# A change to a kernel

A Trainium2 kernel in Tile for eight cores. Each change is traced through the code before it is run; then its result is given, and at the end why.

## The inputs

From the reference program:

~~~python
kernel_name = 'mk_xattn_ffn_d1_seqx_r8_f20e63'
~~~

The reference program's inputs, by name, type and shape, before any split over the cores:

~~~text
x: bfloat16 [16, 128, 256]
fside_S2_0: bfloat16 [128]
ctx_2048: bfloat16 [16, 128, 256]
L0_xattn_k: bfloat16 [16, 256]
L0_ffn_w_gate: bfloat16 [256, 8]
L0_ffn_w1: bfloat16 [8, 256, 512]
L0_ffn_w3: bfloat16 [8, 256, 512]
L0_ffn_w2: bfloat16 [8, 512, 256]
~~~

## The kernel

This version passes the check below.

~~~python
import numpy as np
import ml_dtypes
from concourse import mybir
import concourse.bass as bass
from concourse.libnrt import PhysicalAddress, logical_to_physical_core_id
from concourse.kernels.custom_comms.operand import get_peer_info
F32 = mybir.dt.float32
BF = mybir.dt.bfloat16
ALU = mybir.AluOpType
AF = mybir.ActivationFunctionType
CORES = ("core_a", "core_b", "hbm")
EPS = 1e-5
C = 64
LIMIT_BITS = 0x42800000
def input_shard_spec():
    return {
        "x": (None, CORES, None),
        "ctx_2048": (None, CORES, None),
        "fside_S2_0": (CORES,),
        "L0_xattn_k": (CORES, None),
    }
def phys_of(arm, q):
    lg = arm.logical - arm.logical % 8 + q
    return PhysicalAddress.from_phys(logical_to_physical_core_id(lg, arm.node_id_4), node_id=arm.node_id_4)
def const_table():
    t = np.zeros((128, 128 * 4 + 64 + 8), np.float32)
    p = np.arange(128)[:, None]
    m = np.arange(128)[None, :]
    t[:, 0:128] = p == m
    t[:, 128:256] = p + m == 127
    t[:, 256:384] = (p % 16) == (m % 16)
    t[:, 384:512] = p <= m
    t[:, 512:576] = np.arange(1, 65)[None, :]
    t[:, 576:584] = -2e-7 * np.arange(8)[None, :]
    return t.astype(ml_dtypes.bfloat16)
def kernel(tc, ins, outs):
    nc = tc.nc
    x, ctx, kk, bias = ins["x"], ins["ctx_2048"], ins["L0_xattn_k"], ins["fside_S2_0"]
    wg, w1, w3, w2 = ins["L0_ffn_w_gate"], ins["L0_ffn_w1"], ins["L0_ffn_w3"], ins["L0_ffn_w2"]
    out = outs[0]
    V = nc.vector
    ctab = nc.inline_tensor(const_table())
    zero = nc.inline_tensor(np.zeros((2, 128), ml_dtypes.bfloat16))
    with (
        tc.sbuf_pool(name="const", bufs=1) as cp,
        tc.sbuf_pool(name="work", bufs=2) as wp,
        tc.tile_pool(name="dr", bufs=1, space=bass.MemoryType.DRAM) as dp,
        tc.psum_pool(name="pbig", bufs=4) as pbig,
        tc.psum_pool(name="pt", bufs=2) as pt,
        tc.psum_pool(name="pacc", bufs=1) as pacc,
    ):
        pad = dp.tile([2, 384], BF, name="pad")
        ct = cp.tile([128, 584], BF, name="ct")
        sk = cp.tile([128, 2], BF, name="sk")
        wgs = cp.tile([128, 2, 8], BF, name="wgs")
        xs = [cp.tile([128, 256], BF, name="xs%d" % h) for h in range(2)]
        cs = [cp.tile([128, 256], BF, name="cs%d" % h) for h in range(2)]
        def rows(t, h):
            return t[:, h * 8:(h + 1) * 8, :].rearrange("b i l -> i b l")
        nc.scalar.dma_start(out=pad[:, 128:384], in_=kk[:, :])
        nc.sync.dma_start(out=xs[0][:], in_=rows(x, 0))
        nc.gpsimd.dma_start(out=pad[:, 0:128], in_=zero[:, :])
        nc.sync.dma_start(out=cs[0][:], in_=rows(ctx, 0))
        nc.gpsimd.dma_start(out=ct[:, 0:256], in_=ctab[:, 0:256])
        nc.sync.dma_start(out=xs[1][:], in_=rows(x, 1))
        nc.sync.dma_start(out=cs[1][:], in_=rows(ctx, 1))
        w1s = [cp.tile([128, 2, 2, 512], BF, name="w1s%d" % q) for q in range(4)]
        for h in range(2):
            nc.gpsimd.dma_start(out=sk[:, h:h + 1], in_=bias[h * 8:h * 8 + 8].unsqueeze(1).unsqueeze(2).to_broadcast([8, 16, 1]))
        nc.gpsimd.dma_start(out=ct[:, 256:584], in_=ctab[:, 256:584])
        nc.gpsimd.dma_start(out=wgs[:], in_=wg[:, :].rearrange("(k p) e -> p k e", p=128))
        nc.scalar.preload_act_table_set("natural_log_exp_and_others")
        warm = cp.tile([128, 512], BF, name="warm")
        V.memset(warm[:].bitcast(mybir.dt.uint32), 0)
        epsb = cp.tile([128, 1], F32, name="epsb")
        V.memset(epsb[:], EPS)
        ones = cp.tile([128, 128], BF, name="ones")
        V.memset(ones[:], 1.0 / 256)
        rcv = [cp.tile([128, 8, 256], BF, name="rcv%d" % h) for h in range(2)]
        V.memset(rcv[0][:].bitcast(mybir.dt.uint32), 0)
        V.memset(rcv[1][:, 0:4, :].bitcast(mybir.dt.uint32), 0)
        nc.scalar.copy(rcv[1][:, 4:8, :].rearrange("p c l -> p (c l)").bitcast(F32).rearrange("p (a n) -> p a n", a=2), warm[:].bitcast(F32).unsqueeze(1).to_broadcast([128, 2, 256]))
        with tc.collective(replica_groups=[list(range(8))], shared_outs=[rcv[0][:], rcv[1][:]], sems=2) as cc, tc.manual_schedule():
            body(tc, nc, cp, wp, dp, pbig, pt, pacc, rcv, cc, ctab, pad, ct, sk, wgs, xs, cs, warm, epsb, ones,
                 w1s, w1, w3, w2, out)
def body(tc, nc, cp, wp, dp, pbig, pt, pacc, rcv, cc, ctab, pad, ct, sk, wgs, xs, cs, warm, epsb, ones, w1s, w1, w3, w2, out):
    V, S, T, G, D = nc.vector, nc.scalar, nc.tensor, nc.gpsimd, nc.sync
    gt = [cp.tile([128, 256], BF, name="gt%d" % h) for h in range(2)]
    gn = [cp.tile([128, 256], BF, name="gn%d" % h) for h in range(2)]
    w3s = [cp.tile([128, 2, 2, 512], BF, name="w3s%d" % q) for q in range(4)]
    w2s = [cp.tile([128, 2, 4, 256], BF, name="w2s%d" % q) for q in range(4)]
    def load_w(q):
        D.dma_start(out=w1s[q][:], in_=w1[2 * q:2 * q + 2].rearrange("e (k p) i -> p e k i", p=128))
        D.dma_start(out=w3s[q][:], in_=w3[2 * q:2 * q + 2].rearrange("e (k p) i -> p e k i", p=128))
        D.dma_start(out=w2s[q][:], in_=w2[2 * q:2 * q + 2].rearrange("e (k p) i -> p e k i", p=128))
    for h in range(2):
        p0 = pad[:]
        D.dma_start(out=gt[h][:], in_=bass.AP(p0.tensor, p0.offset + h * 384 + 1, [[1, 128], [1, 256]]))
    for q in range(4):
        load_w(q)
    ident = ct[:, 0:128]
    flipm = ct[:, 128:256]
    bmask = ct[:, 256:384]
    tri = ct[:, 384:512]
    iota1 = ct[:, 512:576]
    tie = ct[:, 576:584]
    skf = cp.tile([128, 2], F32, name="skf")
    mh = [cp.tile([128, 128], BF, name="mh%d" % h) for h in range(2)]
    acc = [pacc.tile([128, 512], F32, name="acc%d" % h) for h in range(2)]
    res = [cp.tile([128, 256], F32, name="res%d" % h) for h in range(2)]
    xn = [cp.tile([128, 256], BF, name="xn%d" % h) for h in range(2)]
    P = [[cp.tile([128, 2, C], BF, name="P%d%d" % (h, q)) for q in range(4)] for h in range(2)]
    PTs = [cp.tile([128, 4, 128], BF, name="PTs%d" % h) for h in range(2)]
    wgh = cp.tile([128, 2, 2, 8], BF, name="wgh")
    z = [dict(), dict()]
    def warmup(n, w=512):
        wt = pbig.tile([128, 512], F32, name="wt", tag="big")
        for i in range(n):
            T.matmul(wt[:, 0:w], warm[:, 0:128], warm[:, 0:w], start=True, stop=True)
    def ln_stats(h):
        st = wp.tile([128, 6], F32, name="st")
        mv = wp.tile([128, 2], F32, name="mv")
        rs = wp.tile([128, 1], F32, name="rs")
        V.bn_stats(st[:], xs[h][:])
        z[h].update(st=st, mv=mv, rs=rs)
    def ln_rs(h):
        st, mv, rs = z[h]["st"], z[h]["mv"], z[h]["rs"]
        V.bn_aggr(mv[:], st[:])
        S.activation(rs[:], mv[:, 1:2], AF.Ln, bias=epsb[:])
        S.activation(rs[:], rs[:], AF.Exp, scale=-0.5)
    def ln_apply(h, E=V):
        v = cp.tile([128, 256], BF, name="v%d" % h)
        E.tensor_scalar(out=v[:], in0=xs[h][:], scalar1=z[h]["mv"][:, 0:1], scalar2=z[h]["rs"][:, 0:1], op0=ALU.subtract, op1=ALU.mult)
        z[h]["v"] = v
    def trans(h, src, name, evac):
        tp = pt.tile([128, 2, 128], BF, name="tp", tag="t")
        for s in range(2):
            T.transpose(tp[:, s, :], src[:, s * 128:(s + 1) * 128], ident)
        o = cp.tile([128, 2, 128], BF, name="%s%d" % (name, h))
        evac(o[:], tp[:])
        z[h][name] = o
    def toeplitz(h, evac):
        gp = pt.tile([128, 256], F32, name="gp", tag="t")
        T.matmul(gp[:], flipm, gt[h][:], start=True, stop=True)
        evac(gn[h][:], gp[:])
    def gate_mean():
        gm = acc[1][:, 256:264]
        for s in range(2):
            T.matmul(gm, ones[:], wgs[:, s, :], start=s == 0, stop=s == 1)
        z[0]["gm"] = gm
    def gate_prep():
        wf = wp.tile([128, 2, 8], F32, name="wf")
        V.tensor_tensor(out=wf[:], in0=wgs[:], in1=z[0]["gm"].unsqueeze(1).to_broadcast([128, 2, 8]), op=ALU.subtract)
        G.tensor_scalar(out=wf[:], in0=wf[:], scalar1=1.0 / 30.0, scalar2=None, op0=ALU.mult)
        G.tensor_copy(wgh[:, 0], wf[:])
        G.tensor_tensor(out=wgh[:, 1], in0=wf[:], in1=wgh[:, 0], op=ALU.subtract)
    def kvm(h, s, E=V):
        kv = cp.tile([128, 8, 8, 16], BF, name="kv%d%d" % (h, s))
        E.tensor_tensor(
            out=kv[:],
            in0=z[h]["vT"][:, s, :].rearrange("p (i b) -> p i b", i=8).unsqueeze(2).to_broadcast([128, 8, 8, 16]),
            in1=z[h]["cT"][:, s, :].rearrange("p (j b) -> p j b", j=8).unsqueeze(1).to_broadcast([128, 8, 8, 16]),
            op=ALU.mult)
        z[h]["kv%d" % s] = kv
    def vxm(h, E=G):
        vx = wp.tile([128, 256], BF, name="vx")
        E.tensor_tensor(out=vx[:], in0=z[h]["v"][:], in1=cs[h][:], op=ALU.mult)
        z[h]["vx"] = vx
    def upm(h):
        up = pt.tile([128, 256], F32, name="up", tag="t")
        T.matmul(up[:], mh[h][:], z[h]["vx"][:], start=True, stop=True)
        z[h]["up"] = up
    def pum(h):
        pu = wp.tile([128, 256], BF, name="pu")
        V.tensor_tensor(out=pu[:], in0=z[h]["up"][:], in1=cs[h][:], op=ALU.mult)
        z[h]["pu"] = pu
    def resid(h):
        T.matmul(acc[h][:, 0:256], ident, xs[h][:], start=True, stop=False)
    def skipsum(h):
        T.matmul(acc[h][:, 0:256], ident, z[h]["pu"][:], start=False, stop=False)
    def conv(h, s, c):
        y = pbig.tile([128, 4, 8, 16], F32, name="y", tag="big")
        def sl(t):
            return z[h]["kv%d" % t][:, 4 * c:4 * c + 4].rearrange("p i j b -> p (i j b)")
        yo = y[:].rearrange("p i j b -> p (i j b)")
        if s == 0:
            T.matmul(yo, gn[h][:, 0:128], sl(0), start=True, stop=True)
        else:
            T.matmul(yo, gn[h][:, 128:256], sl(0), start=True, stop=False)
            T.matmul(yo, gn[h][:, 0:128], sl(1), start=False, stop=True)
        z[h]["y%d%d" % (s, c)] = y
    def ycopy(h, s, c):
        yb = wp.tile([128, 4, 8, 16], BF, name="yb", bufs=4)
        S.copy(yb[:], z[h]["y%d%d" % (s, c)][:])
        z[h]["y%d%d" % (s, c)] = yb
    def prod(h, s, c):
        src = z[h]["y%d%d" % (s, c)]
        pr = wp.tile([128, 4, 8, 16], BF, name="pr", bufs=4)
        V.tensor_tensor(
            out=pr[:], in0=src[:],
            in1=z[h]["cT"][:, s, c * 64:(c + 1) * 64].rearrange("p (i b) -> p i b", i=4).unsqueeze(2).to_broadcast([128, 4, 8, 16]),
            op=ALU.mult)
        z[h]["pr%d%d" % (s, c)] = pr
    def isum(h, s, c, last=False):
        pr = z[h]["pr%d%d" % (s, c)]
        for i in range(4):
            T.matmul(acc[h][:, s * 128:(s + 1) * 128], pr[:, i].rearrange("p j b -> p (j b)"), ident, start=False, stop=last and i == 3)
    def r_sb(h):
        sb = wp.tile([128, 256], BF, name="sb")
        S.copy(sb[:], acc[h][:, 0:256])
        z[h]["sb"] = sb
    def r_res(h):
        S.copy(res[h][:], acc[h][:, 0:256])
    def r_stats(h):
        sb = z[h]["sb"]
        st = wp.tile([128, 6], F32, name="st2")
        mv = wp.tile([128, 2], F32, name="mv2")
        V.bn_stats(st[:], sb[:])
        z[h].update(mv2=mv, st2=st)
    def r_aggr(h):
        V.bn_aggr(z[h]["mv2"][:], z[h]["st2"][:])
    def r_trans(h, evac=S.copy):
        trans(h, z[h]["sb"], "sT", evac)
    def r_logits(h):
        lg = acc[h][:, 256:264]
        for s in range(2):
            for u in range(2):
                T.matmul(lg, z[h]["sT"][:, s, :], wgh[:, u, s, :], start=s == 0 and u == 0, stop=s == 1 and u == 1)
        z[h]["lg"] = lg
    def r_pick(h, fill=()):
        fill = list(fill)
        def gap():
            if fill:
                fill.pop(0)()
        mv, lg = z[h]["mv2"], z[h]["lg"]
        I32 = mybir.dt.int32
        ve, nv, y0, a1, y1, a2, y2 = [wp.tile([128, 1], F32, name="nw%d" % i) for i in range(7)]
        nr, m8 = [wp.tile([128, 8], F32, name="rt%d" % i) for i in range(2)]
        mask = wp.tile([128, 8], BF, name="mask")
        V.tensor_scalar(out=ve[:], in0=mv[:, 1:2], scalar1=EPS, scalar2=None, op0=ALU.add)
        V.tensor_scalar(out=nv[:], in0=mv[:, 1:2], scalar1=EPS, scalar2=-0.5, op0=ALU.add, op1=ALU.mult)
        V.tensor_scalar(out=y0[:].bitcast(I32), in0=ve[:].bitcast(I32), scalar1=-0.5, scalar2=float(0x5F3759DF), op0=ALU.mult, op1=ALU.add)
        V.scalar_tensor_tensor(out=a1[:], in0=y0[:], scalar=nv[:, 0:1], in1=y0[:], op0=ALU.mult, op1=ALU.mult)
        V.scalar_tensor_tensor(out=nr[:], in0=lg, scalar=y0[:, 0:1], in1=tie, op0=ALU.mult, op1=ALU.add)
        V.scalar_tensor_tensor(out=y1[:], in0=a1[:], scalar=1.5008909, in1=y0[:], op0=ALU.add, op1=ALU.mult)
        gap()
        V.max(m8[:], nr[:])
        V.scalar_tensor_tensor(out=a2[:], in0=y1[:], scalar=nv[:, 0:1], in1=y1[:], op0=ALU.mult, op1=ALU.mult)
        V.tensor_scalar(out=mask[:], in0=nr[:], scalar1=m8[:, 1:2], scalar2=None, op0=ALU.is_ge)
        gap()
        V.scalar_tensor_tensor(out=y2[:], in0=a2[:], scalar=1.5000006, in1=y1[:], op0=ALU.add, op1=ALU.mult)
        gap()
        z[h].update(mask=mask, rs2=y2)
    def r_xn(h):
        V.tensor_scalar(out=xn[h][:], in0=z[h]["sb"][:], scalar1=z[h]["mv2"][:, 0:1], scalar2=z[h]["rs2"][:, 0:1], op0=ALU.subtract, op1=ALU.mult)
    def r_cum(h):
        cum = acc[h][:, 264:272]
        T.matmul(cum, tri, z[h]["mask"][:], start=True, stop=True)
        z[h]["cum"] = cum
    def r_key(h):
        key = wp.tile([128, 8], BF, name="key")
        V.tensor_tensor(out=key[:], in0=z[h]["cum"], in1=z[h]["mask"][:], op=ALU.mult)
        z[h]["key"] = key
    def r_tanh(h):
        t = wp.tile([128, 8], F32, name="rt2")
        S.activation(t[:], z[h]["lg"], AF.Tanh, scale=z[h]["rs2"][:, 0:1])
        z[h]["t"] = t
    def r_P(h, q, E=V):
        E.tensor_tensor(
            out=P[h][q][:],
            in0=iota1.unsqueeze(1).to_broadcast([128, 2, C]),
            in1=z[h]["key"][:, 2 * q:2 * q + 2].unsqueeze(2).to_broadcast([128, 2, C]),
            op=ALU.is_equal)
    def r_w0(h):
        t = z[h]["t"]
        tm, d = [wp.tile([128, 8], F32, name="rw%d" % i) for i in range(2)]
        V.max(tm[:], t[:])
        G.tensor_scalar(out=d[:], in0=t[:], scalar1=tm[:, 0:1], scalar2=None, op0=ALU.subtract)
        z[h]["d"] = d
    def r_w1(h):
        th, den = [wp.tile([128, 8], F32, name="rv%d" % i) for i in range(2)]
        S.activation(th[:], z[h]["d"][:], AF.Tanh, scale=15.0)
        G.tensor_scalar(out=den[:], in0=th[:], scalar1=-1.0, scalar2=1.0, op0=ALU.mult, op1=ALU.add)
        z[h].update(th=th, den=den)
    def r_w2(h):
        th, den = z[h]["th"], z[h]["den"]
        ed = wp.tile([128, 8], F32, name="ed")
        ssum = wp.tile([128, 1], F32, name="ssum")
        z[h].update(ed=ed, ssum=ssum)
        return [
            lambda: V.reciprocal(den[:], den[:]),
            lambda: V.scalar_tensor_tensor(out=ed[:], in0=th[:], scalar=1.0, in1=den[:], op0=ALU.add, op1=ALU.mult, accum_out=ssum[:]),
            lambda: V.reciprocal(ssum[:], ssum[:]),
        ]
    def r_w3(h):
        ed, ssum = z[h]["ed"], z[h]["ssum"]
        w = wp.tile([128, 8], BF, name="w")
        z[h]["w"] = w
        G.tensor_scalar(out=w[:], in0=ed[:], scalar1=ssum[:, 0:1], scalar2=None, op0=ALU.mult)
        PW = [wp.tile([128, 2, C], BF, name="PW%d" % q) for q in range(4)]
        for q in range(4):
            G.tensor_tensor(out=PW[q][:], in0=P[h][q][:], in1=w[:, 2 * q:2 * q + 2].unsqueeze(2).to_broadcast([128, 2, C]), op=ALU.mult)
        z[h]["PW"] = PW
    def r_PT(h):
        ptp = pt.tile([128, 4, 128], BF, name="ptp", tag="t")
        for q in range(4):
            T.transpose(ptp[:, q, :], z[h]["PW"][q][:].rearrange("p e c -> p (e c)"), ident)
        V.tensor_copy(PTs[h][:], ptp[:])
    U = [(0, 0), (1, 0), (2, 0), (0, 1), (1, 1), (3, 0), (2, 1), (3, 1)]
    f = {}
    def gather(k):
        if k >= len(U):
            return
        q, h = U[k]
        xgp = pt.tile([128, 2, 128], F32, name="xgp", tag="t")
        for s in range(2):
            T.matmul(xgp[:, s, :], xn[h][:, s * 128:(s + 1) * 128], P[h][q][:].rearrange("p e c -> p (e c)"), start=True, stop=True)
        xg = wp.tile([128, 2, 128], BF, name="xg", bufs=3)
        S.copy(xg[:], xgp[:])
        f[k, "xg"] = xg
    def hid(k, mid=None):
        if k >= len(U):
            return
        q, h = U[k]
        xg = f[k, "xg"]
        h1 = pbig.tile([128, 2, 4, C], F32, name="h1", tag="big")
        h3 = pbig.tile([128, 2, 4, C], F32, name="h3", tag="big")
        sg = wp.tile([128, 2, 4, C], BF, name="sg")
        for hp, ws in ((h1, w1s[q]), (h3, w3s[q])):
            for e in range(2):
                for ib in range(4):
                    for s in range(2):
                        T.matmul(hp[:, e, ib, :], ws[:, e, s, ib * 128:(ib + 1) * 128], xg[:, s, e * C:(e + 1) * C], start=s == 0, stop=s == 1)
            if hp is h1:
                S.activation(sg[:], h1[:], AF.Silu)
                if mid is not None:
                    mid()
        f[k, "h1"], f[k, "h3"], f[k, "sg"] = h1, h3, sg
    def gate(k):
        if (k, "hh") in f:
            return
        h3, sg = f[k, "h3"], f[k, "sg"]
        hh = wp.tile([128, 2, 4, C], BF, name="hh")
        V.tensor_tensor(out=hh[:], in0=h3[:], in1=sg[:], op=ALU.mult)
        f[k, "hh"] = hh
    def down(k):
        q, h = U[k]
        gate(k)
        hh = f[k, "hh"]
        yp = pt.tile([128, 256], F32, name="yp", tag="t")
        for ib in range(4):
            for e in range(2):
                T.matmul(yp[e * C:(e + 1) * C, :], hh[:, e, ib, :], w2s[q][:, e, ib, :], start=ib == 0, stop=ib == 3)
        ys = wp.tile([128, 256], BF, name="ys", bufs=4)
        S.copy(ys[:], yp[:])
        f[k, "ys"] = ys
    def scatter(k):
        if k < 0:
            return
        q, h = U[k]
        n = [u[1] for u in U[:k]].count(h)
        T.matmul(acc[h][:, 256:512], PTs[h][:, q, :], f[k, "ys"][:], start=n == 0, stop=n == 3)
    def count_over():
        cnt = acc[1][0:1, 272:288]
        for h in range(2):
            T.matmul(cnt[:, h * 8:(h + 1) * 8], tri[:, 127:128], z[h]["mask"][:], start=True, stop=True)
        most = wp.tile([1, 1], F32, name="most")
        V.tensor_reduce(out=most[:], in_=cnt, op=ALU.max, axis=mybir.AxisListType.X)
        z[0]["most"] = most
    def load_over():
        z[0]["over"] = nc.values_load(
            z[0]["most"][:].bitcast(mybir.dt.int32),
            engines=[mybir.EngineType.PE, mybir.EngineType.DVE, mybir.EngineType.Activation])
    xT = cp.tile([128, 2, 2, 128], BF, name="xT")
    wo = cp.tile([128, 2, 8], F32, name="wo")
    hho = cp.tile([128, 4, 256], BF, name="hho")
    sgo = cp.tile([128, 2, 256], BF, name="sgo")
    def late_tokens(n, k):
        with tc.If(z[0]["over"] > LIMIT_BITS):
            ha, hb = [f[k, i][:].rearrange("p e i c -> p (e i c)").rearrange("p (j t) -> p j t", j=2) for i in ("h1", "h3")]
            if n == 0:
                tp = f[k, "h1"][:].rearrange("p e i c -> p (e i c)").bitcast(BF).rearrange("p (h s t) -> p h s t", h=4, s=2)
                for h in range(2):
                    for s in range(2):
                        T.transpose(tp[:, h, s, :], xn[h][:, s * 128:(s + 1) * 128], ident)
                    S.copy(xT[:, :, h, :], tp[:, h])
                    V.scalar_tensor_tensor(out=wo[:, h, :], in0=z[h]["key"][:], scalar=float(C), in1=z[h]["w"][:], op0=ALU.is_gt, op1=ALU.mult)
            for q in (2 * n, 2 * n + 1):
                for e in range(2):
                    for ip in range(2):
                        for t, ws in ((ha, w1s[q]), (hb, w3s[q])):
                            for j in range(2):
                                ib = 2 * ip + j
                                for s in range(2):
                                    T.matmul(t[:, j, :], ws[:, e, s, ib * 128:(ib + 1) * 128], xT[:, s].rearrange("p h t -> p (h t)"), start=s == 0, stop=s == 1)
                        S.activation(sgo[:], ha, AF.Silu)
                        V.tensor_tensor(out=hho[:, 2 * ip:2 * ip + 2, :], in0=hb, in1=sgo[:], op=ALU.mult)
                    for h in range(2):
                        for ib in range(4):
                            T.matmul(ha[:, h, :], hho[:, ib, h * 128:(h + 1) * 128], w2s[q][:, e, ib, :], start=ib == 0, stop=ib == 3)
                        ex = 2 * q + e
                        V.scalar_tensor_tensor(out=res[h][:], in0=ha[:, h, :], scalar=wo[:, h, ex:ex + 1], in1=res[h][:], op0=ALU.mult, op1=ALU.add)
    def finish_half(h):
        V.tensor_tensor(out=rcv[h][:, 0, :], in0=acc[h][:, 256:512], in1=res[h][:], op=ALU.add)
        send(h)
    def send(h):
        for arm in tc.SwitchCoreId(engines=[mybir.EngineType.Pool]):
            r = arm.logical % 8
            if r != 0:
                info = get_peer_info(arm.pa, phys_of(arm, 0))
                cc.remote_dma(rcv[h][:, r, :], rcv[h][:, 0, :], remote_sem=cc.sems[h], pid=info.peer_pid,
                              routing_id=info.peer_routing_id, dma_engine_mask=info.peer_dma_mask)
            else:
                cc.wait_entry_barrier(synchronizes=[])
                tot = sum(bin(get_peer_info(phys_of(arm, q), arm.pa).peer_dma_mask).count("1") for q in range(1, 8))
                cc.wait_inc(cc.sems[h], tot, acquire=[rcv[h][:]])
        D.dma_start(
            out=out[:, :, :].rearrange("b (c h j) l -> h j b c l", c=8, h=2, j=8)[h],
            in_=rcv[h][:])
    warmup(7)
    ln_stats(0)
    ln_rs(0)
    ln_apply(0)
    trans(0, cs[0], "cT", S.copy)
    vxm(0, V)
    ln_stats(1)
    warmup(1, 128)
    trans(0, z[0]["v"], "vT", V.tensor_copy)
    ln_rs(1)
    G.tensor_copy(skf[:], sk[:])
    G.tensor_scalar(out=mh[0][:], in0=bmask, scalar1=skf[:, 0:1], scalar2=None, op0=ALU.mult)
    kvm(0, 0)
    toeplitz(0, S.copy)
    trans(1, cs[1], "cT", S.copy)
    kvm(0, 1)
    ln_apply(1, G)
    gate_mean()
    conv(0, 0, 0)
    conv(0, 0, 1)
    upm(0)
    ycopy(0, 0, 1)
    conv(0, 1, 0)
    gate_prep()
    pum(0)
    conv(0, 1, 1)
    prod(0, 0, 0)
    ycopy(0, 1, 0)
    ycopy(0, 1, 1)
    trans(1, z[1]["v"], "vT", S.copy)
    vxm(1)
    G.tensor_scalar(out=mh[1][:], in0=bmask, scalar1=skf[:, 1:2], scalar2=None, op0=ALU.mult)
    kvm(1, 1, G)
    resid(0)
    skipsum(0)
    isum(0, 0, 0)
    prod(0, 0, 1)
    isum(0, 0, 1)
    toeplitz(1, S.copy)
    prod(0, 1, 0)
    isum(0, 1, 0)
    prod(0, 1, 1)
    isum(0, 1, 1, True)
    kvm(1, 0)
    r_sb(0)
    r_res(0)
    resid(1)
    upm(1)
    r_stats(0)
    conv(1, 0, 0)
    r_trans(0)
    S.preload_act_table_set("silu_and_others")
    conv(1, 0, 1)
    r_aggr(0)
    pum(1)
    r_logits(0)
    skipsum(1)
    r_pick(0)
    r_cum(0)
    ycopy(1, 0, 0)
    ycopy(1, 0, 1)
    r_xn(0)
    r_key(0)
    r_P(0, 0)
    conv(1, 1, 0)
    gather(0)
    prod(1, 0, 0)
    r_P(0, 1)
    gather(1)
    prod(1, 0, 1)
    isum(1, 0, 0)
    conv(1, 1, 1)
    ycopy(1, 1, 0)
    ycopy(1, 1, 1)
    prod(1, 1, 0)
    prod(1, 1, 1)
    hid(0, lambda: isum(1, 0, 1))
    isum(1, 1, 0)
    isum(1, 1, 1, True)
    r_tanh(0)
    for q in range(2, 4):
        r_P(0, q)
    r_sb(1)
    gate(0)
    r_stats(1)
    r_w0(0)
    hid(1, lambda: r_trans(1, V.tensor_copy))
    r_w1(0)
    r_aggr(1)
    r_res(1)
    gather(2)
    r_logits(1)
    r_pick(1, r_w2(0))
    down(0)
    r_w3(0)
    hid(2, lambda: r_cum(1))
    gate(1)
    r_xn(1)
    r_key(1)
    r_P(1, 0)
    r_P(1, 1)
    count_over()
    down(1)
    gather(3)
    r_tanh(1)
    gate(2)
    for q in range(2, 4):
        r_P(1, q)
    r_w0(1)
    r_PT(0)
    hid(3)
    r_w1(1)
    for op in r_w2(1):
        op()
    r_w3(1)
    gather(4)
    down(2)
    scatter(0)
    scatter(1)
    load_over()
    hid(4)
    gather(5)
    down(3)
    scatter(2)
    late_tokens(0, 3)
    hid(5, lambda: r_PT(1))
    gather(6)
    down(4)
    scatter(3)
    hid(6)
    gather(7)
    down(5)
    scatter(4)
    hid(7)
    down(6)
    scatter(5)
    late_tokens(1, 6)
    finish_half(0)
    down(7)
    scatter(6)
    scatter(7)
    finish_half(1)
~~~

## The check

Each version is built for the chip and then run in the instruction-level simulator with its race detector on. The run must end, and the outputs must be finite and agree with the reference within bounds. A version can fail by a data race, a semaphore race, a deadlock, NaN or inf, wrong values, a read of memory that it has not written, or a refusal by the build. The simulator fills memory that was never written with NaN and refuses most reads of bytes that still belong to an earlier tile. Tile gives a tile its slot at its first write; tiles of one tag take their slots in the order in which the code first writes them, while other ready work may be reordered; a deadlock over slots is found when the kernel is built.

## Change 1, to the kernel above

~~~diff
--- before.py
+++ after.py
@@ -61,13 +61,12 @@
         nc.sync.dma_start(out=xs[0][:], in_=rows(x, 0))
         nc.gpsimd.dma_start(out=pad[:, 0:128], in_=zero[:, :])
         nc.sync.dma_start(out=cs[0][:], in_=rows(ctx, 0))
-        nc.gpsimd.dma_start(out=ct[:, 0:256], in_=ctab[:, 0:256])
+        nc.gpsimd.dma_start(out=ct[:, 0:384], in_=ctab[:, 0:384])
         nc.sync.dma_start(out=xs[1][:], in_=rows(x, 1))
         nc.sync.dma_start(out=cs[1][:], in_=rows(ctx, 1))
         w1s = [cp.tile([128, 2, 2, 512], BF, name="w1s%d" % q) for q in range(4)]
         for h in range(2):
             nc.gpsimd.dma_start(out=sk[:, h:h + 1], in_=bias[h * 8:h * 8 + 8].unsqueeze(1).unsqueeze(2).to_broadcast([8, 16, 1]))
-        nc.gpsimd.dma_start(out=ct[:, 256:584], in_=ctab[:, 256:584])
         nc.gpsimd.dma_start(out=wgs[:], in_=wg[:, :].rearrange("(k p) e -> p k e", p=128))
         nc.scalar.preload_act_table_set("natural_log_exp_and_others")
         warm = cp.tile([128, 512], BF, name="warm")
~~~

### Trace

1. The diff has two hunks in effect.
   - The gpsimd load `ct[:, 0:256]` from `ctab[:, 0:256]` becomes `ct[:, 0:384]` from `ctab[:, 0:384]`. It touches tile `ct` [128, 584] BF, pool `const`, and the inline DRAM table `ctab`.
   - The later gpsimd load `ct[:, 256:584]` from `ctab[:, 256:584]` is removed. No tag, PSUM bank or explicit semaphore changes.

2. Widened load. Destination columns 0..383 lie inside the 584 of `ct`. Source columns 0..383 lie inside the table's width, 128 * 4 + 64 + 8 = 584. Both sides are BF (`t.astype(ml_dtypes.bfloat16)`), so there is no cast. Each partition moves a contiguous run of 768 bytes, over 128 partitions. The load is legal on the Pool queue. It now brings `ident` (0:128), `flipm` (128:256) and `bmask` (256:384).

3. Removed load. Columns 256:584 had one writer. After the change 256:384 is covered by the widened load, and 384:584 is 200 columns, or 400 bytes per partition, that need another writer. Question: does any other line write them?
   - The kernel function's remaining `ct` lines are the allocation `ct = cp.tile([128, 584], BF, name="ct")`, the one DMA, and the pass into `body`.
   - In `body` the names are views: `tri = ct[:, 384:512]`, `iota1 = ct[:, 512:576]`, `tie = ct[:, 576:584]`. Each is used only as an input.
   - `ctab` is also passed to `body`, and no line there reads it. No DMA in `load_w` or the `gt` loop names `ct`.

   So columns 384:584 are never written by the kernel.

4. Question: are those columns really read, on an unconditional path?
   - `r_pick(0)` contains `V.scalar_tensor_tensor(out=nr[:], in0=lg, scalar=y0[:, 0:1], in1=tie, op0=ALU.mult, op1=ALU.add)`. It reads `ct[:, 576:584]` on 128 partitions, and nothing guards it.
   - `r_cum(0)` runs `T.matmul(cum, tri, z[h]["mask"][:], start=True, stop=True)`, which reads 384:512.
   - `r_P(0, 0)` compares `iota1` with the key, which reads 512:576.
   - `count_over()` reads `tri[:, 127:128]`.

   All of these are straight-line calls before any `tc.If`. The first in code order is the `tie` read in `r_pick(0)`.

5. What the first read meets. The tile `ct` gets its slot at its first write, the widened DMA, so the slot exists and is 584 wide. Only part of it has been filled. The pool is `bufs=1` and the tile has its own name, so no earlier `ct` tile left usable values there. The simulator fills unwritten memory with NaN.
   Question: does this surface as a refused read or as NaN in arithmetic? The check lists a read of memory the version has not written as a failure of its own. If the read were instead let through, `nr` would be lg * y0 + NaN = NaN in all 8 columns, a NaN seen on the way. The event that causes either is the read of unwritten bytes in `tie`, and it comes first.

6. Reads before that point. `trans(0, cs[0], "cT", S.copy)` needs `ident`, `toeplitz(0, ...)` needs `flipm`, and `mh[0]` takes `in0=bmask` on gpsimd. All three are within 0:384, written by the single DMA, and Tile puts the dependency on it. `bmask` now arrives with that load rather than the removed one, and the wait follows the tile's writer. These close.

7. Ordering and blocked waits. The removed DMA was the only increment that readers of 384:584 depended on. Tile generates semaphores from recorded accesses, so with no writer recorded there is no producer tick to wait for. No printed line waits on that load by hand, so no wait is left unmet and no cycle is introduced. The neighbours on the Pool queue, the `sk` and `wgs` loads, write other tiles and do not rely on the removed one.

8. Space. `ct` keeps its shape and nothing grows.

9. Could the builder refuse it? Every other access keeps its shape and engine, and step 2 found the widened load legal, so no hardware rule is newly broken. A tile that is partly written looks written at tile granularity, and the printed lines show no builder check that forbids it.

10. Weighing. One fault, certain on every schedule: `tri`, `iota1` and `tie` lose their only writer while all three are read unconditionally. The first in code order is `tie` in `r_pick(0)`. NaN in `nr`, and later in `cum` and the outputs, is only the consequence should the read be let through. The forecast is a failure by a read of never-written memory, with NaN as the nearest alternative.

Verdict before the run: it reads memory that it has not written, or goes out of bounds (chance of passing: 2 in 100).

### Result

The version read memory that it had not written, or went out of bounds.

~~~text
concourse.bass_interp.WorkerFailure: Worker process crashed during simulation: 1 (exit code 1), 2 (exit code 1), 3 (exit code 1), 4 (exit code 1), 5 (exit code 1), 6 (exit code 1), 7 (exit code 1), 8 (exit code 1)
Worker 1 raised RuntimeError: Attempt to read data for sbuf tensor ct_114 (id: 6) accessed memory that's uninitialized
(The other workers' errors are in this exception's `raised`, and on stderr.)
~~~

## Trying a fix

Steps 3 and 4 found this fault: the message's sbuf tensor `ct_114` is tile `ct`, whose columns 384:584 lost their only writer. One load of all 584 columns supplies `tri`, `iota1` and `tie`, and keeps both the early `bmask` and the dropped second load.

~~~diff
--- before.py
+++ after.py
@@ -62,5 +62,5 @@
         nc.gpsimd.dma_start(out=pad[:, 0:128], in_=zero[:, :])
         nc.sync.dma_start(out=cs[0][:], in_=rows(ctx, 0))
-        nc.gpsimd.dma_start(out=ct[:, 0:384], in_=ctab[:, 0:384])
+        nc.gpsimd.dma_start(out=ct[:, 0:584], in_=ctab[:, 0:584])
         nc.sync.dma_start(out=xs[1][:], in_=rows(x, 1))
         nc.sync.dma_start(out=cs[1][:], in_=rows(ctx, 1))
~~~

The load now fills every column of `ct`, and the table is exactly 584 columns wide, so each view has written bytes and a writer for Tile to wait on. The values equal those of the passing kernel. Both sides stay bf16, each partition moves 1168 contiguous bytes, and no tile grows. The longer transfer shifts when readers of `ct` may start. A second, hidden fault is unlikely, because nothing else changed. Chance of passing: 97 in 100.

The patched version passed the check.

The run confirms that writing all 584 columns of `ct` is enough for the check; the patched version was not run on a chip. The patch cures the fault and adds no wait by hand. It gives up a shorter first load: readers of `ident` and `flipm` now depend on a DMA that also carries 384:584. A separate load of those columns, placed before their first readers, is another place to mend.

## Why change 1 failed

The deciding rule, that a read must be of written bytes, comes from the check and the message. Before the change, `nc.gpsimd.dma_start(out=ct[:, 256:584], in_=ctab[:, 256:584])` wrote the columns behind `tri`, `iota1` and `tie`. The read refused is likely that of `tie` in `r_pick(0)`: `r_cum(0)` needs its `mask`, and `r_P(0, 0)` the key made after that.

On a chip (not run) the bytes would be whatever SBUF held. The code shows that the tie-break, the cumulative count and the slot comparison would use them, so routing could be wrong without any error being certain.

The trace in hindsight. The forecast reached the real cause. Steps 3 and 4 decided it, and they hold: the search for another writer of 384:584, and the unguarded reads of `tie`, `tri` and `iota1`. Step 5 left open whether the fault surfaces as a refused read or as NaN; the message settles it as a refused read. Step 9's doubt about the builder is settled too, since the run reached simulation. Step 9 leaned on unseen builder behaviour, though the verdict did not depend on it. Step 10's NaN in the outputs is not shown: `r_P` uses `key` only in the comparison `ALU.is_equal`, and `late_tokens` only in `ALU.is_gt`, so wrong but finite outputs were as possible had the read been let through. No second fault was named, and the pass of the patched version shows none.

To carry over. When loads of a constant table are merged or moved, add up the column ranges still written and compare them with every named view of the tile, down to the last columns.
